# A change to a kernel

A Trainium2 kernel in raw Bass. Each change is traced through the code before it is run; then its result is given, and at the end why.

## The kernel

This version passes the check below. Parts that the changes do not touch are left out, as marked.

~~~python
from contextlib import ExitStack
import numpy as np
import concourse.bass as bass
from concourse import mybir
F32 = mybir.dt.float32
F16 = mybir.dt.float16
BF16 = mybir.dt.bfloat16
I32 = mybir.dt.int32
ALU = mybir.AluOpType
ACT = mybir.ActivationFunctionType
AX = mybir.AxisListType
P = 128
B, C, N = 8, 32, 512
ROWS = B * C
RT = ROWS // P
KC = N // P
QB = P // C
METHODS = 4
WIN = 10
NUM_BITS = 10
CONSTANTS = ("ident", "identb", "iota", "headmask", "mask", "mask0", "times", "kvmask")
class Steps:
    def __init__(self, eng, sem, base=0):
        self.eng, self.sem, self.base, self.n = eng, sem, base, 0
    def __call__(self, ins):
        self.n += 1
        ins.then_inc(self.sem, 1)
        self.eng.wait_ge(self.sem, self.base + self.n)
# ... lines 29 to 38 left out
class Scope:
# ... lines 40 to 46 left out
    def sb(self, name, shape, dt=F32):
        return self.stack.enter_context(self.nc.sbuf_tensor(f"{self.name}_{name}", shape, dt))
    def ps(self, name, shape):
        bank = self.stack.enter_context(self.nc.psum_tensor(f"{self.name}_{name}", [P, N], F32))
        seen = bank[0:shape[0], 0:int(np.prod(shape[1:]))]
        if len(shape) == 3:
            return seen.rearrange("p (a b) -> p a b", b=shape[2])
        if len(shape) == 4:
            return seen.rearrange("p (a b c) -> p a b c", b=shape[2], c=shape[3])
        return seen
    def sem(self, name):
        handle = self.nc.alloc_semaphore(f"{self.name}_{name}")
        USED.append(handle)
        return handle
def phase_setup(nc, T, D):
    with Scope(nc, "setup") as s:
        loaded = s.sem("loaded")
        with nc.Block() as block:
            @block.sync
            def _(sp):
                sp.dma_start(T["x"][:], D["x"].rearrange("b c n -> (b c) n").rearrange("(t p) n -> p t n", p=P)).then_inc(loaded, 16)
                for name in CONSTANTS:
                    sp.dma_start(T[name][:], D[name]).then_inc(loaded, 16)
                sp.wait_ge(loaded, 16 * (1 + len(CONSTANTS)))
            @block.vector
            def _(dve):
                nc.vector.memset(T["ones"][:], 1.0)
def phase_layernorm(nc, T, name):
    with Scope(nc, name) as s:
# ... lines 76 to 82 left out
        step, var_ready, std_ready, xn_ready, turn_ready = (s.sem(n) for n in ("step", "var", "std", "xn", "turn"))
        with nc.Block() as block:
            @block.vector
            def _(dve):
# ... lines 87 to 90 left out
                nc.vector.tensor_scalar(var[:], mv[:, :, 1], 1e-5, None, ALU.add).then_inc(var_ready, 1)
# ... lines 92 to 94 left out
                for t in range(RT):
                    nc.vector.tensor_scalar(T["xn"][:, t, :], T["x"][:, t, :], mv[:, t, 0:1], rstd[:, t:t + 1],
                                            ALU.subtract, ALU.mult).then_inc(xn_ready, 1)
# ... lines 98 to 100 left out
            def _(act):
                act.wait_ge(var_ready, 1)
                nc.scalar.activation(std[:], var[:], ACT.Sqrt).then_inc(std_ready, 1)
                act.wait_ge(turn_ready, 2)
                nc.scalar.copy(T["xnT"][:, :, P:2 * P], turned[1][:].rearrange("p (c r) -> p c r", c=KC))
            @block.tensor
            def _(pe):
                for t in range(RT):
                    pe.wait_ge(xn_ready, t + 1)
                    for c in range(KC):
                        last = nc.tensor.transpose(turned[t][:, c * P:(c + 1) * P], T["xn"][:, t, c * P:(c + 1) * P], T["ident"][:])
                    last.then_inc(turn_ready, 1)
def phase_sort(nc, T, D):
    with Scope(nc, "sort") as s:
        rows = s.sb("rows", [C, N])
        low = s.sb("low", [C, 2])
        high = s.sb("high", [C, 2])
# ... lines 118 to 123 left out
        BT = B * KC
        S = s.sb("S", [P, 3, METHODS, BT], I32)
        S2 = s.sb("S2", [P, 3, METHODS, BT], I32)
        flip = s.sb("flip", [P, 2 * BT], I32)
        diff = s.sb("diff", [P, 2 * BT], I32)
        turn = s.sb("turn", [P, 2 * BT], I32)
        key = s.sb("key", [P, METHODS * BT], I32)
        keyHi = s.sb("keyHi", [P, METHODS * BT], I32)
# ... lines 132 to 139 stand in the diff
        tri = s.sb("tri", [P, P])
# ... lines 141 to 147 stand in the diff
            @block.sync
            def _(sp):
                for c in range(3):
                    sp.dma_start(rows[c * B:(c + 1) * B, :], D["ctx_4096"][:, c, :]).then_inc(loaded, 16)
                sp.dma_start(pts[:], D["pts"].rearrange("p (c t) -> p c t", t=KC)).then_inc(loaded, 16)
                sp.wait_ge(low_ready, 1)
                sp.dma_start(low_d.rearrange("(c k) -> c k", k=2), low[0:3 * B, :]).then_inc(low_out, 16)
                sp.wait_ge(low_out, 16)
                sp.dma_start(lowB[:], bass.AP(low_d.tensor, 0, [[0, P], [2, 3 * B], [1, 2]])).then_inc(low_in, 16)
# ... lines 157 to 160 left out
                for m in range(METHODS):
                    sp.dma_start(keysB[:, m * w:(m + 1) * w],
                                 bass.AP(keys_d.tensor, m * w, [[0, P], [1, w]])).then_inc(keys_in, 16)
            @block.gpsimd
            def _(pool):
                nc.gpsimd.memset(tri[:], 1.0).then_inc(lstep, 1)
                pool.wait_ge(lstep, 1)
                nc.gpsimd.affine_select(out=tri[:], in_=tri[:], compare_op=ALU.is_gt, fill=0.0, base=0,
                                        pattern=[[-1, P]], channel_multiplier=1).then_inc(tri_ready, 1)
            @block.tensor
            def _(pe):
                pe.wait_ge(key_ready, 1)
                nc.tensor.transpose(keyP[:], key[:].bitcast(F32), T["ident"][:]).then_inc(turned, 1)
            @block.vector
            def _(dve):
# ... lines 176 to 184 left out
                vec.tensor_scalar(low[R, 1:2], high[R, 1:2], float(2 ** NUM_BITS - 1), None, ALU.mult).then_inc(low_ready, 1)
# ... lines 186 to 235 left out
                                         op0=ALU.logical_shift_left, op1=ALU.bitwise_or).then_inc(key_ready, 1)
                dve.wait_ge(turned, 1)
                vec.tensor_copy(keyT[:], keyP[:]).then_inc(keyT_ready, 1)
                go(vec.memset(below[:], 0.0))
# ... lines 240 to 257 stand in the diff
SPAN = BLK + WIN - 1
PAD = WIN // 2
BLOCKS = -(-N // BLK)
NP = BLOCKS * BLK
# ... lines 262 to 268 stand in the diff
        turn_ready = s.sem("turn")
        with nc.Block() as block:
            @block.tensor
            def _(pe):
                for t in range(RT):
                    for c in range(KC):
                        last = nc.tensor.transpose(turned[t][:, c * P:(c + 1) * P], T[src][:, t, c * P:(c + 1) * P], T["ident"][:])
                    last.then_inc(turn_ready, 1)
            @block.vector
            def _(dve):
                dve.wait_ge(turn_ready, 1)
                nc.vector.tensor_copy(T[dst][:, :, 0:P], turned[0][:].rearrange("p (c r) -> p c r", c=KC))
            @block.scalar
            def _(act):
                act.wait_ge(turn_ready, 2)
                nc.scalar.copy(T[dst][:, :, P:2 * P], turned[1][:].rearrange("p (c r) -> p c r", c=KC))
def phase_order(nc, T, D, src, srcT, W, name):
    with Scope(nc, name) as s:
# ... lines 287 to 293 stand in the diff
            s.sem(n) for n in ("piece", "place", "used", "out", "step"))
        feat_out, feat_in, pad_step = s.sem("featout"), s.sem("featin"), s.sem("pad")
        ext, F4 = W["ext"], W["F4"]
        MT = METHODS * KC
        with nc.Block() as block:
            @block.sync
            def _(sp):
                sp.dma_start(feat_d.rearrange("(t p n) -> p t n", p=P, n=N), T[src][:]).then_inc(feat_out, 16)
                sp.wait_ge(feat_out, 16)
                for m in range(METHODS):
                    sp.dma_start(F4[m * C:(m + 1) * C, :, 0:N], feat_d.rearrange("(b c n) -> c b n", c=C, n=N)).then_inc(feat_in, 16)
                sp.wait_ge(feat_in, 16 * METHODS)
            @block.gpsimd
            def _(pool):
                nc.gpsimd.memset(F4[:, :, N:NP], 0.0)
                nc.gpsimd.memset(ext[:, :, 0:PAD], 0.0)
                pool.wait_ge(order_out, B + 2)
                nc.gpsimd.tensor_copy(ext[:, :, PAD + N:EXT], ext[:, :, PAD + N - 1:PAD + N].to_broadcast([P, B, EXT - PAD - N]))
            @block.vector
            def _(dve):
                vec = nc.vector
                with dve.Fori(0, B // 2) as pair:
                    go = Steps(dve, step, pair * 8)
                    for u in range(2):
# ... lines 318 to 324 left out
                        for m in range(METHODS):
                            for t in range(KC):
                                i = m * KC + t
                                dve.wait_ge(place_used, pair * (2 * MT) + (u * MT + i + 1))
                                vec.tensor_scalar(place[i % RING][:], W["iota"][:],
                                                  T["rank"][:, bass.ds((b * KC) + (m * B * KC + t), 1)], None,
                                                  ALU.is_equal).then_inc(place_ready, 1)
            @block.tensor
            def _(pe):
                pe.sem_inc(place_used, RING)
# ... lines 335 to 348 left out
            def _(act):
                act.sem_inc(order_out, 2)
                with act.Fori(0, B // 2) as pair:
                    for u in range(2):
                        act.wait_ge(place_used, pair * (2 * MT) + (RING + (u + 1) * MT))
                        nc.scalar.copy(ext[:, bass.ds(pair * 2 + u, 1), PAD:PAD + N],
                                       ordered[u][:].unsqueeze(1)).then_inc(order_out, 1)
def phase_window_weights(nc, T, D, W, which, O, name):
    perm = PERM[which]
    G = O // C
    PER = P // O
    NG = B // PER
    ext, F4 = W["ext"], W["F4"]
    with Scope(nc, name) as s:
# ... lines 363 to 375 left out
        loaded, made, split, done, copied, own_made, own_copied, step = (
            s.sem(n) for n in ("loaded", "made", "split", "done", "copied", "ownmade", "owncopied", "step"))
        rounded = s.sem("rounded")
        with nc.Block() as block:
            @block.sync
            def _(sp):
                sp.dma_start(lin[:], D[f"lin{which}"]).then_inc(loaded, 16)
                for r in range(PER):
                    sp.dma_start(convT[:, r * O:(r + 1) * O], D[f"convT{which}"]).then_inc(loaded, 16)
                sp.dma_start(bl[:], D[f"blin{which}"].rearrange("(p o) -> p o", o=1)).then_inc(loaded, 16)
            @block.tensor
            def _(pe):
# ... lines 388 to 394 left out
                pe.wait_ge(split, 1)
                i = 0
                for g in range(NG):
                    for h in range(HEADS):
                        if i >= 2:
                            pe.wait_ge(copied, i - 1)
                        for r in range(PER):
                            rows = slice(r * O, (r + 1) * O)
# ... lines 403 to 408 left out
                for g in range(NG):
                    if g >= 2:
                        pe.wait_ge(own_copied, g - 1)
                    for r in range(PER):
                        rows = slice(r * O, (r + 1) * O)
# ... lines 414 to 418 left out
            def _(dve):
# ... lines 420 to 428 left out
                    go(vec.tensor_scalar(wd[:, h, :], wp[:, O:2 * O], T["headmask"][:, h:h + 1], None, ALU.mult))
                vec.memset(W["own"][:, :, N:NP], 0.0).then_inc(split, 1)
                for g in range(NG):
                    dve.wait_ge(own_made, g + 1)
                    vec.tensor_scalar(W["own"][:, g, 0:N], cp[g % 2][:], bias[:], None, ALU.add).then_inc(own_copied, 1)
            @block.scalar
            def _(act):
                i = 0
                for g in range(NG):
                    for h in range(HEADS):
                        act.wait_ge(done, i + 1)
                        nc.scalar.copy(W["VT"][:, g, h, 0:N], vp[i % 2][:])
                        nc.scalar.copy(W["VT"][:, g, h, N:EXT], vq[i % 2][:]).then_inc(copied, 1)
                        i += 1
def phase_window_attention(nc, T, D, W, O, name):
    G = O // C
    PER = P // O
    NG = B // PER
    M = BLK * WIN
    K = HEADS * SPAN
# ... lines 449 to 456 stand in the diff
        prob = [s.sb(f"prob{u}", [M, QB, HEADS, SPAN]) for u in range(2)]
        pnorm = [s.sb(f"pnorm{u}", [M, QB, HEADS, SPAN]) for u in range(2)]
        top = [s.sb(f"top{u}", [M, HC]) for u in range(2)]
        total = [s.sb(f"total{u}", [M, HC]) for u in range(2)]
        inv = [s.sb(f"inv{u}", [M, HC]) for u in range(2)]
        probT = [s.sb(f"probT{u}", [K, QB * M]) for u in range(2)]
        vwin = [s.sb(f"vwin{u}", [P, G, HEADS, SPAN]) for u in range(2)]
        vT = [s.sb(f"vT{u}", [K, G * P]) for u in range(2)]
        H = s.sb("H", [P, G, NP * WIN])
        halves = {part: s.sb(part, [P, QB, HEADS, EXT], F16) for part in ("hi", "lo")}
# ... lines 467 to 477 left out
        (diff_ready, score_ready, sub_done, exp_done, inv_done, norm_done, win_ready, turned, copied, out_ready, added,
         top_done, sum_done, pstep, var_ready, std_ready, mult_done) = (
            s.sem(n) for n in ("diff", "score", "sub", "exp", "inv", "norm", "win", "turned", "copied", "outr", "added",
                               "top", "sum", "pstep", "var", "std", "mult"))
        def ticks(eng, body, before=None):
            for q in range(B // QB):
# ... lines 484 to 487 left out
                pairs = (BLOCKS - FIRST) // 2
                with eng.Fori(0, pairs) as j:
                    for u in range(2):
                        body(q, j * 2 + (FIRST + u), (FIRST + u) % 2)
                for t in range(FIRST + 2 * pairs, TICKS):
# ... lines 493 to 507 stand in the diff
                    f = F4[:, q * QB:(q + 1) * QB, bass.ds(k * BLK, BLK)]
                    ins = nc.gpsimd.tensor_tensor(diff[u][:], spread, f.unsqueeze(3).to_broadcast([P, QB, BLK, WIN]),
                                                  ALU.subtract)
                    if isinstance(t, int) and t == 0:
                        go = Steps(pool, pstep, q * 2 * PAD)
                        for n in range(PAD):
                            go(ins)
                            w = n + PAD
                            e0 = ext[:, q * QB:(q + 1) * QB, PAD:PAD + w]
                            last = ext[:, q * QB:(q + 1) * QB, PAD + w:PAD + w + 1]
                            own = F4[:, q * QB:(q + 1) * QB, n:n + 1]
                            go(nc.gpsimd.tensor_tensor(diff[u][:, :, n, 0:w], e0, own.to_broadcast([P, QB, w]), ALU.subtract))
                            ins = nc.gpsimd.tensor_tensor(diff[u][:, :, n, w:WIN], last.to_broadcast([P, QB, WIN - w]),
# ... lines 521 to 529 stand in the diff
                                            inv[u][:].unsqueeze(2).to_broadcast([M, HC, SPAN]), ALU.mult
                                            ).then_inc(norm_done, 1)
# ... lines 532 to 549 stand in the diff
                        for part, last in (("hi", False), ("lo", True)):
                            mm = nc.tensor.matmul(scoreP[u][:, r], diff[u][:, r].rearrange("p n i -> p (n i)"),
                                                  halves[part][:, r, :, bass.ds(k * BLK, SPAN)],
# ... lines 553 to 562 stand in the diff
                                            pe_ident[0:M, 0:M])
                    for g in range(G):
                        mm = nc.tensor.transpose(vP[u][:, g * P:(g + 1) * P], vwin[u][:, g].rearrange("p h w -> p (h w)"),
# ... lines 566 to 574 stand in the diff
                        mm = nc.tensor.matmul(outP[u][at:at + O, g, :], vT[u][:, g * P + at:g * P + at + O],
# ... lines 576 to 621 stand in the diff
            @block.vector
# ... lines 623 to 642 stand in the diff
                    go = Steps(dve, sum_done, q * BLOCKS + k)
# ... lines 644 to 661 stand in the diff
                            for c in range(WIN):
                                vec.bn_stats(stats[:, q * G + g, c, :], H[:, g, c * N:(c + 1) * N])
                            vec.tensor_reduce(best[:, q * G + g, :], H[:, g, 0:N * WIN].rearrange("p (n i) -> p n i", i=WIN),
# ... lines 665 to 675 stand in the diff
                for g in range(NG):
                    go(vec.bn_aggr(mv[:, g, :], stats[:, g].rearrange("p c k -> p (c k)")))
                vec.tensor_scalar(var[:], mv[:, :, 1], 1e-5, None, ALU.add).then_inc(var_ready, 1)
                dve.wait_ge(std_ready, 1)
# ... lines 680 to 685 left out
def phase_conv3(nc, T, D, f1, f2):
    with Scope(nc, "conv3") as s:
# ... lines 688 to 696 left out
        cleared, loaded, made, var_ready, std_ready, step = (s.sem(n) for n in ("clear", "loaded", "made", "var", "std", "step"))
        wt = D["conv3T"]
        with nc.Block() as block:
            @block.vector
            def _(dve):
# ... lines 702 to 710 left out
                vec.tensor_scalar(var[:], mv[:, :, 1], 1e-5, None, ALU.add).then_inc(var_ready, 1)
# ... lines 712 to 720 left out
            def _(act):
                act.wait_ge(var_ready, 1)
                nc.scalar.activation(std[:], var[:], ACT.Sqrt).then_inc(std_ready, 1)
            @block.sync
            def _(sp):
                sp.wait_ge(cleared, 3)
                for r in range(QB):
                    d = slice(r * C, (r + 1) * C)
                    sp.dma_start(w0[d, d], wt[0:C, :]).then_inc(loaded, 16)
                    sp.dma_start(w1[d, d], wt[C:2 * C, :]).then_inc(loaded, 16)
                    h = (r % 2) * 64
                    sp.dma_start(w2[h:h + 64, r // 2, d], wt[2 * C:4 * C, :]).then_inc(loaded, 16)
            @block.tensor
            def _(pe):
                pe.wait_ge(loaded, 16 * 3 * QB)
                for t in range(RT):
                    nc.tensor.matmul(acc[t][:], w0[:], T["xn"][:, t, :], start=True, stop=False)
                    nc.tensor.matmul(acc[t][:], w1[:], f1[:, t, :], start=False, stop=False)
                    nc.tensor.matmul(acc[t][:], w2[:, 0, :], f2[:, 2 * t, :], start=False, stop=False)
                    nc.tensor.matmul(acc[t][:], w2[:, 1, :], f2[:, 2 * t + 1, :], start=False, stop=True).then_inc(made, 1)
QH, HD = 32, 128
INNER = QH * HD
def phase_self_attention(nc, T, D):
    with Scope(nc, "attn") as s:
        wq, wk, wv = ([s.sb(f"w{n}{u}", [P, KC, HD]) for u in range(2)] for n in "qkv")
        qT, kT = (s.sb(n, [P, QH, ROWS]) for n in ("qT", "kT"))
        v = s.sb("v", [P, RT, INNER])
        bq, bk, bv, gq, gk = (s.sb(n, [P, QH]) for n in ("bq", "bk", "bv", "gq", "gk"))
# ... lines 749 to 755 stand in the diff
        with Scope(nc, "proj") as ph:
            qP, kP = ([ph.ps(f"{n}p{u}", [P, ROWS]) for u in range(2)] for n in "qk")
            vP = [ph.ps(f"vp{u}", [P, RT, HD]) for u in range(2)]
            with nc.Block() as block:
# ... lines 760 to 774 left out
                def _(pe):
# ... lines 776 to 788 left out
                                                      start=(c == 0), stop=(c == KC - 1))
                        mm.then_inc(v_made, 1)
                    for u in range(2):
                        head(u, u, 0, True)
# ... lines 793 to 798 stand in the diff
                    def head(h, u, first):
                        act.wait_ge(qk_made, h * 2 + 2)
                        if not first:
                            act.wait_ge(summed, h - 1)
                        for i, (src, bias) in enumerate(((qP, bq), (kP, bk))):
# ... lines 804 to 806 left out
                        nc.scalar.copy(v[:, :, bass.ds(h * HD, HD)], vP[u][:]).then_inc(v_used, 1)
# ... lines 808 to 813 left out
                def _(dve):
# ... lines 815 to 818 left out
                    def head(h, u):
                        dve.wait_ge(qk_made, h * 2 + 2)
                        dve.wait_ge(squared, h * 2 + 2)
                        for src, dst, bias, gain in ((qP, qT, bq, gq), (kP, kT, bk, gk)):
                            vec.tensor_scalar(dst[:, bass.ds(h, 1), :], src[u][:].unsqueeze(1), bias[:, bass.ds(h, 1)],
                                              gain[:, bass.ds(h, 1)], ALU.add, ALU.mult).then_inc(qk_used, 1)
                        vec.tensor_tensor(squares[:], squares[:], sq[u][:], ALU.add).then_inc(summed, 1)
# ... lines 826 to 829 left out
        HH = QH // 2
        with Scope(nc, "att2") as ph:
# ... lines 832 to 840 left out
            rms_made, rms_ready, root_ready, score_made, centred, exp_done, step, turned = (
                ph.sem(n) for n in ("rmsm", "rmsr", "root", "score", "centred", "exp", "step", "turned"))
            with nc.Block() as block:
                @block.tensor
                def _(pe):
                    for t in range(RT):
                        rows = slice(t * P, (t + 1) * P)
# ... lines 848 to 861 left out
                def _(dve):
# ... lines 863 to 865 left out
                    vec.tensor_scalar(rms[:], rmsP[:], 1.0 / INNER, 1e-6, ALU.mult, ALU.add).then_inc(rms_ready, 1)
# ... lines 867 to 870 left out
                    for i in range(4):
# ... lines 872 to 877 left out
                        vec.tensor_tensor(a, a, top[:, i * HH:(i + 1) * HH].unsqueeze(2).to_broadcast([P, HH, C]), ALU.subtract
                                          ).then_inc(centred, 1)
                    for i in range(4):
                        a, r = att[:, i * HH:(i + 1) * HH, :], slice(i * HH, (i + 1) * HH)
                        dve.wait_ge(exp_done, i + 1)
# ... lines 883 to 889 stand in the diff
                    nc.scalar.activation(std[:], rms[:], ACT.Sqrt).then_inc(root_ready, 1)
                    for i in range(4):
                        act.wait_ge(centred, i + 1)
# ... lines 893 to 899 stand in the diff
            bo = po.sb("bo", [P, N])
            wo_in = [po.sem(f"woin{u}") for u in range(4)]
            mixed, taken, wo_used, bo_in, ostep = (po.sem(n) for n in ("mixed", "taken", "woused", "boin", "ostep"))
            with nc.Block() as block:
                @block.sync
                def _(sp):
                    sp.dma_start(bo[:], bass.AP(D["bo"].tensor, 0, [[0, P], [1, N]])).then_inc(bo_in, 16)
                    for u in range(4):
                        sp.dma_start(wo[u][:], D["Wo"][u * P:(u + 1) * P, :]).then_inc(wo_in[u], 16)
                    with sp.Fori(0, QH // 4 - 1) as j:
                        for u in range(4):
                            sp.wait_ge(wo_used, j * 4 + (u + 1))
# ... lines 912 to 929 stand in the diff
                            mm = nc.tensor.matmul(outP[t][:], oT[:, h, t * P:(t + 1) * P], wo[h % 4][:],
                                                  start=(h == 0), stop=(h == QH - 1))
                        mm.then_inc(wo_used, 1)
# ... lines 933 to 944 stand in the diff
                    dve.wait_ge(wo_used, QH)
                    for t in range(RT):
                        go(vec.tensor_tensor(T["x"][:, t, :], outP[t][:], T["x"][:, t, :], ALU.add))
FF, RANK = 1376, 128
FCH = -(-FF // P)
def phase_lowrank_ffn(nc, T, D):
    with Scope(nc, "ffn0") as s:
# ... lines 952 to 965 left out
        loaded, p_made, p_taken, g_made, g_act, hid_ready, z_used, z_made, z_taken, o_made, step = (
            s.sem(n) for n in ("loaded", "pm", "pt", "gm", "ga", "hid", "zu", "zm", "zt", "om", "step"))
        size = [min(P, FF - j * P) for j in range(FCH)]
        with nc.Block() as block:
            @block.sync
            def _(sp):
                tail = size[-1]
                for dst, src in ((u1[:], D["U1"].rearrange("(c p) n -> p c n", p=P)), (v1[:], D["V1"]),
                                 (u2[:, 0:FCH - 1, :], D["U2"][0:(FCH - 1) * P, :].rearrange("(c p) n -> p c n", p=P)),
                                 (u2[0:tail, FCH - 1, :], D["U2"][(FCH - 1) * P:FF, :]), (v2[:], D["V2"]),
                                 (b1[:], D["b1"]), (b2[:], bass.AP(D["b2"].tensor, 0, [[0, P], [1, N]]))):
                    sp.dma_start(dst, src).then_inc(loaded, 16)
# ... lines 978 to 1001 left out
            def _(act):
                act.wait_ge(loaded, 16 * 7)
                for j in range(FCH):
                    act.wait_ge(g_made, j + 1)
                    if j >= 2:
                        act.wait_ge(hid_ready, j - 1)
                    nc.scalar.activation(act_g[j % 2][0:size[j], :], gP[j % 2][0:size[j], 0, :], ACT.Silu,
                                         bias=b1[0:size[j], 0, j:j + 1]).then_inc(g_act, 1)
            @block.vector
            def _(dve):
# ... lines 1012 to 1014 left out
                for j in range(FCH):
# ... lines 1016 to 1018 left out
                    vec.scalar_tensor_tensor(out=hid[j % 2][0:size[j], :], in0=gP[j % 2][0:size[j], 1, :],
                                             scalar=b1[0:size[j], 1, j:j + 1], in1=act_g[j % 2][0:size[j], :],
                                             op0=ALU.add, op1=ALU.mult).then_inc(hid_ready, 1)
# ... lines 1022 to 1028 left out
KVH, XD = 8, 16
REP = 4
def phase_cross_attention(nc, T, D):
    SCH = N // P
    with Scope(nc, "cross") as s:
# ... lines 1034 to 1052 left out
        mixP = s.ps("mix", [P, 2, KVH, XD])
# ... lines 1054 to 1058 left out
        with nc.Block() as block:
# ... lines 1060 to 1073 left out
            def _(pe):
# ... lines 1075 to 1094 left out
                def scores(b, u, g, first):
# ... lines 1096 to 1102 left out
                def turn(b, g, first):
                    pe.wait_ge(exp_done, b * KVH + (g + 1))
                    if not (first and g < 2):
                        pe.wait_ge(turn_taken, b * KVH + (g - 1))
                    for sc in range(SCH):
                        mm = nc.tensor.transpose(turnP[g % 2][:, sc * P:(sc + 1) * P], prob[g % 2][:, sc * P:(sc + 1) * P], T["ident"][:])
                    mm.then_inc(turned, 1)
                def mix(b, u, g, first):
# ... lines 1111 to 1140 left out
            def _(act):
                def batch(b, u, first):
# ... lines 1143 to 1146 left out
                    for g in range(KVH):
# ... lines 1148 to 1150 left out
                        nc.scalar.activation(prob[g % 2][:], scoreP[g % 2][:], ACT.Exp, bias=negtop[u][:, g:g + 1],
                                             accum_out=total[u][:, g:g + 1]).then_inc(exp_done, 1)
# ... lines 1153 to 1205 left out
def phase_state_space(nc, T, D):
    with Scope(nc, "s4") as s:
# ... lines 1208 to 1222 left out
        dr, di, mag, tmp, R = (s.sb(n, [P, N]) for n in ("dr", "di", "mag", "tmp", "R"))
# ... lines 1224 to 1234 left out
        with nc.Block() as block:
# ... lines 1236 to 1248 left out
            def _(act):
                act.wait_ge(loaded, 16 * 9)
                nc.scalar.activation(stepv[:], lstep[:], ACT.Exp).then_inc(step_ready, 1)
# ... lines 1252 to 1275 left out
            def _(dve):
                vec = nc.vector
                go = Steps(dve, go_s)
                mul, add, sub = ALU.mult, ALU.add, ALU.subtract
# ... lines 1280 to 1353 left out
def phase_binary_ffn(nc, T, D):
    WN = KC * FI
    with Scope(nc, "ffn1") as s:
        W = [s.sb(f"W{i}", [P, WN]) for i in range(3)]
        raw = [s.sb(f"raw{u}", [P, WN]) for u in range(2)]
        part = s.sb("part", [P, 3])
# ... lines 1360 to 1368 left out
        junk = s.sb("junk", [P, WN], BF16)
        with nc.Block() as block:
            @block.sync
            def _(sp):
                for i in range(3):
                    sp.dma_start(W[i][:], D[f"fmean{i}"]).then_inc(w_in[i], 16)
                    if i >= 2:
                        sp.wait_ge(w_ready, i - 1)
                    sp.dma_start(raw[i % 2][:], D[f"fw{i}"]).then_inc(w_in[i], 16)
            @block.gpsimd
            def _(pool):
                for i in range(3):
                    pool.wait_ge(w_in[i], 32)
                    nc.gpsimd.tensor_tensor(raw[i % 2][:], raw[i % 2][:], W[i][:], ALU.subtract).then_inc(subbed, 1)
# ... lines 1383 to 1443 left out
def phase_points(nc, T, D):
    with Scope(nc, "points") as s:
# ... lines 1446 to 1449 left out
        with Scope(nc, "win") as w:
            W = {"ext": w.sb("ext", [P, B, EXT]), "F4": w.sb("F4", [P, B, NP]), "iota": T["iota"]}
# ... lines 1452 to 1459 left out
                    W["own"] = v.sb("own", [P, NG, NP])
# ... lines 1461 to 1468 left out
        T = {
            "x": s.sb("x", [P, RT, N]),
            "xn": s.sb("xn", [P, RT, N]),
            "xnT": s.sb("xnT", [P, KC, ROWS]),
            "ident": s.sb("ident", [P, P]),
            "identb": s.sb("identb", [P, P], BF16),
            "ones": s.sb("ones", [P, P]),
            "iota": s.sb("iota", [P, N], F16),
            "headmask": s.sb("headmask", [P, HEADS]),
# ... lines 1478 to 1500 left out
                def _(sp):
                    sp.dma_start(D["out"].rearrange("b c n -> (b c) n").rearrange("(t p) n -> p t n", p=P), T["x"][:]).then_inc(stored, 16)
                    sp.wait_ge(stored, 16)
# ... lines 1504 to 1588 left out
~~~

## The check

Each version is built for the chip and then run in the instruction-level simulator with its race detector on. The run must end, and the outputs must be finite and agree with the reference within bounds. A version can fail by a data race, a semaphore race, a deadlock, NaN or inf, wrong values, a read of memory that it has not written, or a refusal by the build. The simulator fills memory that was never written with NaN and refuses most reads of bytes that still belong to an earlier tile.

## Change 1, to the kernel above

~~~diff
--- before.py
+++ after.py
@@ -132,8 +132,7 @@
         keyLo = s.sb("keyLo", [P, METHODS * BT], I32)
         keyT = s.sb("keyT", [P, P])
         keysB = s.sb("keysB", [P, METHODS * B * N])
-        junk = s.sb("junk", [P, N], BF16)
-        junk2 = s.sb("junk2", [P, P], BF16)
+        junk = [s.sb(f"junk{u}", [P, N], BF16) for u in range(3 * KC - 1)]
         above = s.sb("above", [P, METHODS * B, KC])
         below = s.sb("below", [P, METHODS * B, KC])
         ties = s.sb("ties", [P, METHODS * B, KC])
@@ -141,7 +140,7 @@
         keyP = s.ps("keyP", [P, P])
         (step, loaded, low_ready, low_out, low_in, key_ready, keyT_ready, turned, keys_out, keys_in, lstep, tri_ready) = (
             s.sem(n) for n in ("step", "loaded", "low", "lowout", "lowin", "key", "keyT", "turned", "keysout", "keysin", "lstep", "tri"))
-        lstep2 = s.sem("counted")
+        counted = s.sem("counted")
         low_d = D["scratch_low"]
         keys_d = D["scratch_keys"]
         with nc.Block() as block:
@@ -240,18 +239,29 @@
                 dve.wait_ge(tri_ready, 1)
                 dve.wait_ge(keys_in, 16 * METHODS)
                 keyF = key[:].bitcast(F32)
+                PER_ROW = 3 * KC - 1
+                for u in range(PER_ROW):
+                    vec.memset(junk[u][:], 0.0).then_inc(counted, 1)
                 with dve.Fori(0, METHODS * B) as mb:
-                    turn_of = Steps(dve, lstep2, mb * (3 * KC - 1))
+                    n = 0
                     for t in range(KC):
                         own = keyF[:, bass.ds(mb * KC + t, 1)]
-                        turn_of(vec.tensor_scalar(junk[:, 0:N - t * P], keysB[:, bass.ds(mb * N + t * P, N - t * P)], own,
-                                                  None, ALU.is_lt, ALU.add, accum_out=above[:, bass.ds(mb, 1), t]))
+                        dve.wait_ge(counted, mb * PER_ROW + n + 1)
+                        vec.tensor_scalar(junk[n][:, 0:N - t * P], keysB[:, bass.ds(mb * N + t * P, N - t * P)], own,
+                                          None, ALU.is_lt, ALU.add, accum_out=above[:, bass.ds(mb, 1), t]).then_inc(counted, 1)
+                        n += 1
                         if t:
-                            turn_of(vec.tensor_scalar(junk[:, 0:t * P], keysB[:, bass.ds(mb * N, t * P)], own, None,
-                                                      ALU.is_le, ALU.add, accum_out=below[:, bass.ds(mb, 1), t]))
-                        turn_of(vec.scalar_tensor_tensor(out=junk2[:], in0=keysB[:, bass.ds(mb * N + t * P, P)],
-                                                         scalar=own, in1=tri[:], op0=ALU.is_equal, op1=ALU.mult,
-                                                         accum_out=ties[:, bass.ds(mb, 1), t]))
+                            dve.wait_ge(counted, mb * PER_ROW + n + 1)
+                            vec.tensor_scalar(junk[n][:, 0:t * P], keysB[:, bass.ds(mb * N, t * P)], own,
+                                              None, ALU.is_le, ALU.add, accum_out=below[:, bass.ds(mb, 1), t]
+                                              ).then_inc(counted, 1)
+                            n += 1
+                        dve.wait_ge(counted, mb * PER_ROW + n + 1)
+                        vec.scalar_tensor_tensor(out=junk[n][:, 0:P], in0=keysB[:, bass.ds(mb * N + t * P, P)],
+                                                 scalar=own, in1=tri[:], op0=ALU.is_equal, op1=ALU.mult,
+                                                 accum_out=ties[:, bass.ds(mb, 1), t]).then_inc(counted, 1)
+                        n += 1
+                dve.wait_ge(counted, (METHODS * B + 1) * PER_ROW)
                 go(vec.tensor_tensor(above[:], above[:], below[:], ALU.add))
                 go(vec.tensor_tensor(T["rank"][:].rearrange("p (a t) -> p a t", t=KC), above[:], ties[:], ALU.add))
 BLK = 12
@@ -262,7 +272,7 @@
 EXT = 528
 HEADS = 4
 PERM = ((2, 0, 3, 1), (1, 3, 0, 2))
-LAST_LAG = 3
+SCORE_LAG, SUM_LAG, TURN_LAG, OUT_LAG = 1, 2, 3, 4
 def phase_turn(nc, T, src, dst, name):
     with Scope(nc, name) as s:
         turned = [s.ps(f"turned{t}", [P, KC * P]) for t in range(RT)]
@@ -287,7 +297,7 @@
         feat_d = D[f"scratch_{name}"]
         piece = [s.sb(f"piece{u}", [P, 3, KC, C], BF16) for u in range(2)]
         rest = [s.sb(f"rest{u}", [P, KC, C]) for u in range(2)]
-        RING = 4
+        RING = 8
         place = [s.sb(f"place{u}", [P, N], BF16) for u in range(RING)]
         ordered = [s.ps(f"ordered{u}", [P, N]) for u in range(2)]
         piece_ready, place_ready, place_used, order_out, step = (
@@ -449,8 +459,8 @@
     S = QB * K
     HC = QB * HEADS
     ext, F4 = W["ext"], W["F4"]
-    TICKS = BLOCKS + LAST_LAG
-    FIRST = LAST_LAG + 2
+    TICKS = BLOCKS + OUT_LAG
+    FIRST = OUT_LAG + 3
     INV = 1.0 / float(np.sqrt(np.float32(32)))
     with Scope(nc, name) as s:
         diff = [s.sb(f"diff{u}", [P, QB, BLK, WIN], F16) for u in range(2)]
@@ -493,15 +503,20 @@
                     body(q, t, t % 2)
         def runs(t, lag):
             return not isinstance(t, int) or 0 <= t - lag < BLOCKS
+        def later(q, t, lag):
+            return not isinstance(t, int) or q * BLOCKS + t - lag >= 2
         def block_of(t, lag):
             return t - lag if isinstance(t, int) else t + (-lag)
-        high_ready, low_ready, fin = s.sem("high"), s.sem("low"), s.sem("fin")
+        both = H[:, 0, 0:QB * EXT].bitcast(F16)
+        whole = {part: both[:, i * QB * EXT:(i + 1) * QB * EXT].rearrange("p (b e) -> p b e", e=EXT)
+                 for i, part in enumerate(("hi", "lo"))}
+        high_ready, low_ready, split_done, fin = s.sem("high"), s.sem("low"), s.sem("split"), s.sem("fin")
         with nc.Block() as block:
             @block.gpsimd
             def _(pool):
                 def windows_minus_centre(q, t, u):
                     k = block_of(t, 0)
-                    if not isinstance(t, int) or q * BLOCKS + t >= 2:
+                    if later(q, t, 0):
                         pool.wait_ge(score_ready, q * BLOCKS - 1 + k)
                     e = ext[:, q * QB:(q + 1) * QB, bass.ds(k * BLK, BLK)]
                     spread = bass.AP(e.tensor, e.offset, [list(x) for x in e.ap] + [[1, WIN]])
@@ -521,9 +536,9 @@
                                                           own.to_broadcast([P, QB, WIN - w]), ALU.subtract)
                     ins.then_inc(diff_ready, 1)
                 def normalise(q, t, u):
-                    k = block_of(t, 1)
+                    k = block_of(t, SUM_LAG)
                     pool.wait_ge(inv_done, q * BLOCKS + 1 + k)
-                    if not isinstance(t, int) or q * BLOCKS + t - 1 >= 2:
+                    if later(q, t, SUM_LAG):
                         pool.wait_ge(turned, q * BLOCKS - 1 + k)
                     nc.gpsimd.tensor_tensor(pnorm[u][:].rearrange("p b h w -> p (b h) w"),
                                             prob[u][:].rearrange("p b h w -> p (b h) w"),
@@ -532,18 +547,18 @@
                 def tick(q, t, u):
                     if runs(t, 0):
                         windows_minus_centre(q, t, u)
-                    if runs(t, 1):
-                        normalise(q, t, 1 - u)
+                    if runs(t, SUM_LAG):
+                        normalise(q, t, (u - SUM_LAG) % 2)
                 ticks(pool, tick)
             @block.tensor
             def _(pe):
                 pe_ident = T["ident"]
                 def scores(q, t, u):
-                    k = block_of(t, 0)
+                    k = block_of(t, SCORE_LAG)
                     pe.wait_ge(diff_ready, q * BLOCKS + 1 + k)
-                    if not isinstance(t, int) or q * BLOCKS + t >= 2:
+                    if later(q, t, SCORE_LAG):
                         pe.wait_ge(sub_done, q * BLOCKS - 1 + k)
-                    first = isinstance(t, int) and t == 0
+                    first = isinstance(t, int) and t == SCORE_LAG
                     nc.tensor.matmul(scoreP[u][:], T["identb"][0:M, 0:M], T["mask0" if first else "mask"][:],
                                      start=True, stop=False, skip_group_check=True)
                     for r in range(QB):
@@ -553,10 +568,10 @@
                                                   start=False, stop=last, skip_group_check=True)
                     mm.then_inc(score_ready, 1)
                 def turn(q, t, u):
-                    k = block_of(t, 2)
+                    k = block_of(t, TURN_LAG)
                     pe.wait_ge(norm_done, q * BLOCKS + 1 + k)
                     pe.wait_ge(win_ready, q * BLOCKS + 1 + k)
-                    if not isinstance(t, int) or q * BLOCKS + t - 2 >= 2:
+                    if later(q, t, TURN_LAG):
                         pe.wait_ge(copied, (q * BLOCKS - 1) * 2 + k * 2)
                     for r in range(QB):
                         nc.tensor.transpose(probP[u][:, r * M:(r + 1) * M], pnorm[u][:, r].rearrange("p h w -> p (h w)"),
@@ -566,9 +581,9 @@
                                                  pe_ident[:])
                     mm.then_inc(turned, 1)
                 def weigh(q, t, u):
-                    k = block_of(t, 3)
+                    k = block_of(t, OUT_LAG)
                     pe.wait_ge(copied, (q * BLOCKS + 1) * 2 + k * 2)
-                    if not isinstance(t, int) or q * BLOCKS + t - 3 >= 2:
+                    if later(q, t, OUT_LAG):
                         pe.wait_ge(added, q * BLOCKS - 1 + k)
                     for r in range(QB):
                         g, at = r // PER, (r % PER) * O
@@ -576,46 +591,44 @@
                                               probT[u][:, r * M:(r + 1) * M], start=True, stop=True)
                     mm.then_inc(out_ready, 1)
                 def tick(q, t, u):
-                    if runs(t, 0):
-                        scores(q, t, u)
-                    if runs(t, 2):
-                        turn(q, t, u)
-                    if runs(t, 3):
-                        weigh(q, t, 1 - u)
+                    if runs(t, SCORE_LAG):
+                        scores(q, t, (u - SCORE_LAG) % 2)
+                    if runs(t, TURN_LAG):
+                        turn(q, t, (u - TURN_LAG) % 2)
+                    if runs(t, OUT_LAG):
+                        weigh(q, t, (u - OUT_LAG) % 2)
                 def before(q):
-                    pe.wait_ge(low_ready, HEADS * (q + 1))
+                    pe.wait_ge(low_ready, q + 1)
                 ticks(pe, tick, before)
             @block.scalar
             def _(act):
                 def exponent(q, t, u):
-                    k = block_of(t, 0)
+                    k = block_of(t, SCORE_LAG)
                     act.wait_ge(sub_done, q * BLOCKS + 1 + k)
                     nc.scalar.activation(prob[u][:], prob[u][:], ACT.Exp, scale=INV).then_inc(exp_done, 1)
                 def take_window(q, t, u):
-                    k = block_of(t, 1)
-                    if not isinstance(t, int) or q * BLOCKS + t - 1 >= 2:
+                    k = block_of(t, SUM_LAG)
+                    if later(q, t, SUM_LAG):
                         act.wait_ge(turned, q * BLOCKS - 1 + k)
                     nc.scalar.copy(vwin[u][:], W["VT"][:, q * G:(q + 1) * G, :, bass.ds(k * BLK, SPAN)]).then_inc(win_ready, 1)
                 def bring(q, t, u):
-                    k = block_of(t, 2)
+                    k = block_of(t, TURN_LAG)
                     act.wait_ge(turned, q * BLOCKS + 1 + k)
-                    if not isinstance(t, int) or q * BLOCKS + t - 2 >= 2:
+                    if later(q, t, TURN_LAG):
                         act.wait_ge(out_ready, q * BLOCKS - 1 + k)
                     nc.scalar.copy(probT[u][:], probP[u][:]).then_inc(copied, 1)
                     nc.scalar.copy(vT[u][:], vP[u][:]).then_inc(copied, 1)
                 def tick(q, t, u):
-                    if runs(t, 1):
-                        take_window(q, t, 1 - u)
-                    if runs(t, 0):
-                        exponent(q, t, u)
-                    if runs(t, 2):
-                        bring(q, t, u)
+                    if runs(t, SUM_LAG):
+                        take_window(q, t, (u - SUM_LAG) % 2)
+                    if runs(t, SCORE_LAG):
+                        exponent(q, t, (u - SCORE_LAG) % 2)
+                    if runs(t, TURN_LAG):
+                        bring(q, t, (u - TURN_LAG) % 2)
                 def high_halves(q):
                     if q:
-                        act.wait_ge(score_ready, q * BLOCKS)
-                    for h in range(HEADS):
-                        nc.scalar.activation(halves["hi"][:, :, h, :], ext[:, q * QB:(q + 1) * QB, :], ACT.Copy,
-                                             scale=T["headmask"][:, h:h + 1]).then_inc(high_ready, 1)
+                        act.wait_ge(fin, q * G)
+                    nc.scalar.copy(whole["hi"], ext[:, q * QB:(q + 1) * QB, :]).then_inc(high_ready, 1)
                 ticks(act, tick, high_halves)
                 act.wait_ge(var_ready, 1)
                 nc.scalar.activation(std[:], var[:], ACT.Sqrt).then_inc(std_ready, 1)
@@ -623,20 +636,20 @@
             def _(dve):
                 vec = nc.vector
                 def shift(q, t, u):
-                    k = block_of(t, 0)
+                    k = block_of(t, SCORE_LAG)
                     dve.wait_ge(score_ready, q * BLOCKS + 1 + k)
                     go = Steps(dve, top_done, q * BLOCKS + k)
                     sc = scoreP[u][:].rearrange("p b h w -> p (b h) w")
                     go(vec.tensor_reduce(top[u][:], sc, AX.X, ALU.max))
-                    if not isinstance(t, int) or q * BLOCKS + t >= 2:
+                    if later(q, t, SCORE_LAG):
                         dve.wait_ge(norm_done, q * BLOCKS - 1 + k)
                     vec.tensor_tensor(prob[u][:].rearrange("p b h w -> p (b h) w"), sc,
                                       top[u][:].unsqueeze(2).to_broadcast([M, HC, SPAN]), ALU.subtract).then_inc(sub_done, 1)
                 def sums(q, t, u):
-                    k = block_of(t, 1)
+                    k = block_of(t, SUM_LAG)
                     dve.wait_ge(exp_done, q * BLOCKS + 1 + k)
                     pr = prob[u][:].rearrange("p b h w -> p (b h) w")
-                    if isinstance(t, int) and t == 1:
+                    if isinstance(t, int) and t == SUM_LAG:
                         vec.tensor_tensor(pr, pr, T["times"][0:M].unsqueeze(1).to_broadcast([M, HC, SPAN]), ALU.mult
                                           ).then_inc(mult_done, 1)
                         dve.wait_ge(mult_done, q + 1)
@@ -644,18 +657,18 @@
                     go(vec.tensor_reduce(total[u][:], pr, AX.X, ALU.add))
                     vec.reciprocal(inv[u][:], total[u][:]).then_inc(inv_done, 1)
                 def add_own(q, t, u):
-                    k = block_of(t, 3)
+                    k = block_of(t, OUT_LAG)
                     dve.wait_ge(out_ready, q * BLOCKS + 1 + k)
                     own = W["own"][:, q * G:(q + 1) * G, bass.ds(k * BLK, BLK)].unsqueeze(3).to_broadcast([P, G, BLK, WIN])
                     vec.tensor_tensor(H[:, :, bass.ds(k * M, M)].rearrange("p g (n i) -> p g n i", i=WIN),
                                       outP[u][:].rearrange("p g (n i) -> p g n i", i=WIN), own, ALU.add).then_inc(added, 1)
                 def tick(q, t, u):
-                    if runs(t, 0):
-                        shift(q, t, u)
-                    if runs(t, 1):
-                        sums(q, t, 1 - u)
-                    if runs(t, 3):
-                        add_own(q, t, 1 - u)
+                    if runs(t, SUM_LAG):
+                        sums(q, t, (u - SUM_LAG) % 2)
+                    if runs(t, SCORE_LAG):
+                        shift(q, t, (u - SCORE_LAG) % 2)
+                    if runs(t, OUT_LAG):
+                        add_own(q, t, (u - OUT_LAG) % 2)
                     if isinstance(t, int) and t == TICKS - 1:
                         dve.wait_ge(added, (q + 1) * BLOCKS)
                         for g in range(G):
@@ -665,11 +678,15 @@
                                               AX.X, ALU.max).then_inc(fin, 1)
                         dve.wait_ge(fin, (q + 1) * G)
                 def low_halves(q):
-                    for h in range(HEADS):
-                        dve.wait_ge(high_ready, q * HEADS + h + 1)
-                        vec.scalar_tensor_tensor(out=halves["lo"][:, :, h, :], in0=ext[:, q * QB:(q + 1) * QB, :],
-                                                 scalar=T["headmask"][:, h:h + 1], in1=halves["hi"][:, :, h, :],
-                                                 op0=ALU.mult, op1=ALU.subtract).then_inc(low_ready, 1)
+                    dve.wait_ge(high_ready, q + 1)
+                    vec.tensor_tensor(whole["lo"], ext[:, q * QB:(q + 1) * QB, :], whole["hi"], ALU.subtract
+                                      ).then_inc(split_done, 1)
+                    dve.wait_ge(split_done, q + 1)
+                    for part in ("hi", "lo"):
+                        for h in range(HEADS):
+                            ins = vec.tensor_scalar(halves[part][:, :, h, :], whole[part], T["headmask"][:, h:h + 1], None,
+                                                    ALU.mult)
+                    ins.then_inc(low_ready, 1)
                 ticks(dve, tick, low_halves)
                 tail = s.sem("tail")
                 go = Steps(dve, tail)
@@ -749,7 +766,7 @@
         sq = [s.sb(f"sq{u}", [P, 2, ROWS]) for u in range(2)]
         squares = s.sb("squares", [P, 2, ROWS])
         att = s.sb("att", [P, RT * QH, C])
-        attT = s.sb("attT", [P, RT * QH, C])
+        attT = s.sb("attT", [P, RT * QH, QB, C])
         w_in = [s.sem(f"win{u}") for u in range(2)]
         loaded, qk_made, v_made, qk_used, v_used, squared, summed, scaled, cleared = (
             s.sem(n) for n in ("loaded", "qk", "v", "qkused", "vused", "squared", "summed", "scaled", "clear"))
@@ -793,6 +810,9 @@
                     with pe.Fori(0, QH // 2 - 1) as j:
                         for u in range(2):
                             head(j * 2 + (u + 2), u, j + 1, False)
+                @block.gpsimd
+                def _(pool):
+                    nc.gpsimd.memset(attT[:], 0.0)
                 @block.scalar
                 def _(act):
                     act.wait_ge(loaded, 16 * 5)
@@ -883,7 +903,9 @@
                         go(vec.tensor_reduce(total[:, r], a, AX.X, ALU.add))
                         go(vec.reciprocal(invt[:, r], total[:, r]))
                         go(vec.tensor_tensor(a, a, invt[:, r].unsqueeze(2).to_broadcast([P, HH, C]), ALU.mult))
-                        go(vec.transpose(attT[:, r, :], a))
+                        for d in range(QB):
+                            dd = slice(d * C, (d + 1) * C)
+                            go(vec.transpose(attT[dd, r, d, :], att[dd, r, :]))
                 @block.scalar
                 def _(act):
                     act.wait_ge(rms_ready, 1)
@@ -893,7 +915,8 @@
                         a = att[:, i * HH:(i + 1) * HH, :]
                         nc.scalar.activation(a, a, ACT.Exp).then_inc(exp_done, 1)
         with Scope(nc, "att3") as po:
-            mixP = [po.ps(f"mix{r}", [P, HH, C]) for r in range(QB)]
+            HB = 4
+            mixP = [po.ps(f"mix{u}", [P, HB, P]) for u in range(2)]
             outP = [po.ps(f"o{t}", [P, N]) for t in range(RT)]
             oT = qT
             wo = [po.sb(f"wo{u}", [P, N]) for u in range(4)]
@@ -912,18 +935,15 @@
                             sp.dma_start(wo[u][:], D["Wo"][bass.ds(j * (4 * P) + (u + 4) * P, P), :]).then_inc(wo_in[u], 16)
                 @block.tensor
                 def _(pe):
-                    for i in range(4):
-                        t = i // 2
-                        if i:
-                            pe.wait_ge(taken, QB * i)
-                        for r in range(QB):
-                            rows = slice(r * C, (r + 1) * C)
-                            for h in range(HH):
-                                hh = (i % 2) * HH + h
-                                mm = nc.tensor.matmul(mixP[r][:, h, :], v[rows, t, hh * HD:(hh + 1) * HD],
-                                                      attT[rows, i * HH + h, :], start=True, stop=True)
-                            mm.then_inc(mixed, 1)
-                    pe.wait_ge(taken, QB * 4)
+                    for i in range(RT * QH // HB):
+                        t, h0 = i // (QH // HB), i % (QH // HB) * HB
+                        if i >= 2:
+                            pe.wait_ge(taken, i - 1)
+                        for h in range(h0, h0 + HB):
+                            mm = nc.tensor.matmul(mixP[i % 2][:, h - h0, :], v[:, t, h * HD:(h + 1) * HD],
+                                                  attT[:, t * QH + h].rearrange("p b q -> p (b q)"), start=True, stop=True)
+                        mm.then_inc(mixed, 1)
+                    pe.wait_ge(taken, RT * QH // HB)
                     for h in range(QH):
                         pe.wait_ge(wo_in[h % 4], 16 * (h // 4 + 1))
                         for t in range(RT):
@@ -933,12 +953,12 @@
                 @block.vector
                 def _(dve):
                     vec = nc.vector
-                    for i in range(4):
-                        t, hs = i // 2, slice((i % 2) * HH, (i % 2 + 1) * HH)
-                        for r in range(QB):
-                            dve.wait_ge(mixed, QB * i + r + 1)
-                            vec.tensor_tensor(oT[:, hs, t * P + r * C:t * P + (r + 1) * C], mixP[r][:],
-                                              bv[:, hs].unsqueeze(2).to_broadcast([P, HH, C]), ALU.add).then_inc(taken, 1)
+                    for i in range(RT * QH // HB):
+                        t, h0 = i // (QH // HB), i % (QH // HB) * HB
+                        hs = slice(h0, h0 + HB)
+                        dve.wait_ge(mixed, i + 1)
+                        vec.tensor_tensor(oT[:, hs, t * P:(t + 1) * P], mixP[i % 2][:],
+                                          bv[:, hs].unsqueeze(2).to_broadcast([P, HB, P]), ALU.add).then_inc(taken, 1)
                     go = Steps(dve, ostep)
                     dve.wait_ge(bo_in, 16)
                     go(vec.tensor_tensor(T["x"][:], T["x"][:], bo[:].unsqueeze(1).to_broadcast([P, RT, N]), ALU.add))
~~~

### Trace

1. The diff, in order.
 - Sort: `junk`/`junk2` become 11 bf16 buffers `[P, N]`. `lstep2` becomes `counted`, primed by 11 memsets, and waits run one row behind.
 - `LAST_LAG` is replaced by lags 1, 2, 3, 4.
 - Order: `RING` 4 to 8.
 - Window attention: `TICKS`, `FIRST`, `later`, slot parities, and tick order on DVE. The f16 split goes through `whole`, a view of `H`. New semaphore `split_done`; `high_ready`/`low_ready` count once per q; ACT waits on `fin`.
 - Self attention: `attT` grows to `[P, 64, 4, 32]`, Pool zeroes it, and DVE transposes into its diagonal. `mixP` is 2 banks; `mixed`/`taken` count 16 groups.

2. Sort counts. `PER_ROW = 3*4-1 = 11`; one trip issues 4 + 3 + 4 = 11 instructions. At mb=0, n=0 the wait is `counted >= 1`, memset 0. At mb=0, n=10 it is 11, memset 10. At mb=15, n=4 it is 170; `junk[4]` was last written in row 14, whose increment is number 11+14*11+5 = 170. At mb=31, n=10 it is 352, the increment of row 30, n=10. The last wait is 33*11 = 363, all increments. Can a higher increment meet a wait early? All come from DVE, which the Trainium skill's TensorE page lists as strict FIFO, so the count identifies the instruction. The accumulators hit distinct columns, and `above`, `below`, `ties` are read only after 363. `below` column 0 is zeroed by a stepped memset. Growth is about 10 KiB beside a 64 KiB `keysB`; no space concern shows.

3. `RING = 8`. MT = 16, divisible by 8. PE adds 8 first. For i=8 the wait is 9: 8 plus matmul 0, the last reader of `place[0]`. For i=15, u=1, pair=3: 96+16+16 = 128, so matmul 119 is done, 8 back from 127. ACT waits `RING + (u+1)*MT`, which scales. The PE body is left out.

4. Tick ranges. BLOCKS = 43, TICKS = 47, FIRST = 7, pairs = 18. The loop covers t = 7..42, then 43..46. At t=7 the oldest block is 3, so `later` is rightly true for every lag; at t=42 every block is below 43. Special cases at t = 0, 1, 2 fall before 7, so `mask0`, `times` and the edge windows still meet block 0. Slot `(u - lag) % 2` is k % 2 in both loop halves.

5. Slot reuse inside one q, middle block k=20, q=0. Pool writes `diff[0]` after `score_ready >= 19`, so block 18 is consumed. PE writes `scoreP[0]` after `sub_done >= 19`. DVE writes `prob[0]` after `norm_done >= 19`. Pool writes `pnorm[0]`, and ACT `vwin[0]`, after `turned >= 19`. PE writes `probP`/`vP` after `copied >= 38`, two increments each. ACT writes `probT` after `out_ready >= 19`; PE writes `outP[0]` after `added >= 19`. For `inv[0]`, DVE already passed `norm_done >= 19` in `shift(20)`. All are exact.

6. The q boundary: 43 is odd, so block (1,0) reuses slot 0 right after block (0,42), while the wait counts only to 42. Is each closed elsewhere?
 - `diff[0]`: Pool's `normalise(0,42)` waited `inv_done >= 43`, downstream of the scores.
 - `scoreP[0]`: PE's `turn(0,42)` waited `norm_done >= 43`, after the subtraction.
 - `probP`, `vP`: `weigh(0,42)` waited `copied >= 86`.
 - `outP`: PE waits `low_ready >= 2`, issued after DVE waited `added >= 43`.
 - `prob`, `inv`: the same `added >= 43`, which follows the turn and hence `norm_done` 43.
 - `vwin`: ACT's `bring(0,42)` waited `turned >= 43`. `pnorm` inherits this through `exp_done` 44.
 - `probT`, `vT`: ACT waits `fin >= G`, after `out_ready` 43.
 Every slot is covered.

7. Deadlock over one tick t. Pool waits on DVE's sums of tick t and PE's tick t-1. DVE's sums need ACT's tick t-1; its shift needs PE's scores of tick t. PE needs Pool, ACT and DVE work of t-1 or older. ACT needs DVE and PE of tick t. The graph has no cycle. At the boundary ACT waits for `fin`, which DVE reaches after PE's last `weigh`; nothing there needs the new halves.

8. `whole` over `H`. QB*EXT = 4*528 = 2112 fp32 words, viewed as 4224 halves, two parts of 2112; an `H` row holds 5160 words, so it fits. q=0: ACT writes hi, `high_ready` 1; DVE writes lo, waits `split_done` 1, reads both. May `add_own(0,0)` overwrite `H` before those reads end? DVE first waits `score_ready >= 1`, and PE waited `low_ready >= 1` on the eighth multiply; DVE is in order, so all eight are done. q=1: ACT waits `fin >= G`; each `fin` sits on a reduction behind that group's `bn_stats`. `halves` are rewritten after `added >= 43`, so q=0's matmuls are over. `H` is fully rewritten by 43 blocks of 120 words = 5160.

9. Values of the split. Masking after rounding equals rounding after masking if `headmask` holds 0 and 1, consistent with its use in `wd` and the separate `INV` scale; its contents are left out. The operands are SBUF copies and two-input arithmetic with starts at partition 0, legal on ACT and DVE.

10. `attT`. Pool zeroes it in the projection block, and DVE first writes it in the next block; the kernel already lets block ends order unsignalled memsets such as that of `T["ones"]`. Each transpose takes 32 partitions and 16 runs of 32, whole 32×32 blocks, from and to the same quadrant. Result: `attT[(d,k), head, d, q]`, with off-diagonal blocks zero. The matmul over 128 partitions then gives each batch its own sum; its 128 columns are (b, q), matching `oT[:, hs, t*P:(t+1)*P]`. Head index `i*HH+h` of the quarters equals `t*QH+h`.

11. Mix counts: 64/4 = 16 groups. i=2 waits `taken >= 1`, i=15 waits 14, then 16. DVE waits `mixed >= i+1`. One group fills 4*128*4 = 2048 bytes, one bank; DVE reads the other bank. Each `start=True` clears bits, not data, as the Trainium skill's PSUM page states, so earlier heads survive.

12. Space in attention: weights 12, qT/kT 64, v 32, att 8, attT 32, sq/squares 6, output weights 8, bo 2, the shared T about 16 KiB: roughly 180 KiB plus small vectors, under the 208 KiB of the Trainium skill's SBUF page. Left-out tensors of "att2" prevent an exact total.

13. Weighing. No printed line yields a fault. The riskiest new access is the f16 view over `H`, closed by `act.wait_ge(fin, q * G)` before and `pe.wait_ge(low_ready, q + 1)` after. Residual doubt rests on the size-changing bitcast, the strided transpose and unseen tensors. The forecast is a pass.

Verdict before the run: it passes the check (chance of passing: 83 in 100).

### Result

The version passed the check.

## Why change 1 passed

A near version failed with a data race:

~~~text
RaceCondition: Single-core race (core 0)
WRITE(sort_junk0) without proper synchronization with prior op WRITE(sort_junk0) which is DVE instruction #226, but this WRITE is only synchronized with DVE instructions through #225.
[cut]
~~~

From that version to this one:

~~~diff
--- before.py
+++ after.py
@@ -133,5 +133,5 @@
         keyT = s.sb("keyT", [P, P])
         keysB = s.sb("keysB", [P, METHODS * B * N])
-        junk = [s.sb(f"junk{u}", [P, N], BF16) for u in range(3)]
+        junk = [s.sb(f"junk{u}", [P, N], BF16) for u in range(3 * KC - 1)]
         above = s.sb("above", [P, METHODS * B, KC])
         below = s.sb("below", [P, METHODS * B, KC])
@@ -241,5 +241,5 @@
                 keyF = key[:].bitcast(F32)
                 PER_ROW = 3 * KC - 1
-                for u in range(3):
+                for u in range(PER_ROW):
                     vec.memset(junk[u][:], 0.0).then_inc(counted, 1)
                 with dve.Fori(0, METHODS * B) as mb:
@@ -248,19 +248,19 @@
                         own = keyF[:, bass.ds(mb * KC + t, 1)]
                         dve.wait_ge(counted, mb * PER_ROW + n + 1)
-                        vec.tensor_scalar(junk[n % 3][:, 0:N - t * P], keysB[:, bass.ds(mb * N + t * P, N - t * P)], own,
+                        vec.tensor_scalar(junk[n][:, 0:N - t * P], keysB[:, bass.ds(mb * N + t * P, N - t * P)], own,
                                           None, ALU.is_lt, ALU.add, accum_out=above[:, bass.ds(mb, 1), t]).then_inc(counted, 1)
                         n += 1
                         if t:
                             dve.wait_ge(counted, mb * PER_ROW + n + 1)
-                            vec.tensor_scalar(junk[n % 3][:, 0:t * P], keysB[:, bass.ds(mb * N, t * P)], own,
+                            vec.tensor_scalar(junk[n][:, 0:t * P], keysB[:, bass.ds(mb * N, t * P)], own,
                                               None, ALU.is_le, ALU.add, accum_out=below[:, bass.ds(mb, 1), t]
                                               ).then_inc(counted, 1)
                             n += 1
                         dve.wait_ge(counted, mb * PER_ROW + n + 1)
-                        vec.scalar_tensor_tensor(out=junk[n % 3][:, 0:P], in0=keysB[:, bass.ds(mb * N + t * P, P)],
+                        vec.scalar_tensor_tensor(out=junk[n][:, 0:P], in0=keysB[:, bass.ds(mb * N + t * P, P)],
                                                  scalar=own, in1=tri[:], op0=ALU.is_equal, op1=ALU.mult,
                                                  accum_out=ties[:, bass.ds(mb, 1), t]).then_inc(counted, 1)
                         n += 1
-                dve.wait_ge(counted, METHODS * B * PER_ROW + 3)
+                dve.wait_ge(counted, (METHODS * B + 1) * PER_ROW)
                 go(vec.tensor_tensor(above[:], above[:], below[:], ALU.add))
                 go(vec.tensor_tensor(T["rank"][:].rearrange("p (a t) -> p a t", t=KC), above[:], ties[:], ALU.add))
~~~

The easiest place to break is the sort count, where each DVE write to a scratch buffer waits on a row-shifted value instead of on its neighbour. The passing version has `PER_ROW = 3 * KC - 1` = 11 buffers, 11 priming memsets and 11 instructions per row, indexed `junk[n]`. The wait `mb * PER_ROW + n + 1` therefore admits a write exactly when the previous write to that same buffer has been counted, also across a row edge.

The near version shows what this prevents. It primed 3 buffers and used `junk[n % 3]`. Numbering the instructions g = 11·mb + n, the wait for g+1 covers the three memsets and instructions 0 to g-3. Inside a row that is enough, as the buffer was last used at g-3. At mb=1, n=0 (g=11) the wait is 12 and covers 0 to 8, but `junk[0]` was last written at n=9, g=9, because 11 is no multiple of 3.

The message fits: the write to `sort_junk0` is synchronized through #225, while the prior write is #226. It prints no id for the later write, so mb=1, n=0 is likely. The rule, that a rewrite by DVE needs synchronization, such as a wait, covering the earlier DVE write, comes from the message.

In window attention, `act.wait_ge(fin, q * G)` before and `pe.wait_ge(low_ready, q + 1)` after keep the view over `H` safe.

The trace in hindsight. The forecast was right. Step 2 decided it: it matched the wait 170 at mb=15, n=4 with the row-14 increment, and 352 and 363 recount too. It did not say outright that equal buffer and row counts are what the scheme needs, though its cross-row example tests exactly that. Steps 6 and 8 close the odd-43 boundary and the reuse of `H`.



Steps 3, 9 and 12 rested on left-out lines: the order phase's PE body, the contents of `headmask`, and the "att2" tensors. The result settles those doubts for the check, along with the size-changing bitcast and the strided transpose. It settles nothing about the chip, which was not run.

To carry over. When per-instruction waits in a loop are replaced by a count that runs behind over rotating buffers, compare the reuse distance with the wait's lag across the loop edge. With an index that restarts each trip, three buffers for eleven writes shortens that distance from three to two.
